# A change to a kernel

A Trainium2 kernel in raw Bass. Each change is traced through the code before it is run; then its result is given, and at the end why.

## The inputs

From the reference program:

~~~python
kernel_name = 'mk_flamingo_gated_d2_seqx_r8_06e8e5'
~~~

The reference program's inputs, by name, type and shape:

~~~text
x: float32 [32, 128, 128]
ctx_1024: float32 [32, 128, 128]
g_xattn: float32 [2]
g_ffn: float32 [2]
L0_xattn_Wq: float32 [128, 128]
L0_xattn_bq: float32 [128]
L0_xattn_Wk: float32 [128, 128]
L0_xattn_bk: float32 [128]
L0_xattn_Wv: float32 [128, 128]
L0_xattn_bv: float32 [128]
L0_xattn_Wo: float32 [128, 128]
L0_xattn_bo: float32 [128]
L0_ffn_Wg: float32 [128, 8]
L0_ffn_W1: float32 [8, 128, 256]
L0_ffn_W2: float32 [8, 256, 128]
L1_xattn_Wq: float32 [128, 128]
L1_xattn_Wkv: float32 [128, 256]
L1_ffn_gate_w: float32 [8, 128]
L1_ffn_w1: float32 [8, 128, 512]
L1_ffn_b1: float32 [8, 512]
L1_ffn_w2: float32 [8, 512, 128]
L1_ffn_b2: float32 [8, 128]
~~~

## The kernel

This version passes the check below. Parts that the changes do not touch are left out, as marked.

~~~python
from contextlib import ExitStack
import numpy as np
import concourse.bass as bass
from concourse import mybir
F32 = mybir.dt.float32
F16 = mybir.dt.float16
BF16 = mybir.dt.bfloat16
I32 = mybir.dt.int32
ALU = mybir.AluOpType
ACT = mybir.ActivationFunctionType
AX_X = mybir.AxisListType.X
P = 128
B = 32
D = 128
H = 16
HD = D // H
G = 4
J = 4
E = 8
T = B * P
PAIRS = B // 2
CAP = T // E
HID = (256, 512)
TILE = 256
TILES = (T // TILE + E - 1, 2 * T // TILE + E - 1)
REG = T + TILE
ROW = D + 4
PAD_ROW = 2 * T
LN_EPS = 1e-5
SHIFT = 16384.0
SCALE = (HD ** -0.5, D ** -0.5)
W1COLS = (HID[0], HID[1] + HID[1] // P)
WCOLS = (W1COLS[0] + HID[0], W1COLS[1] + HID[1] + D)
# ... lines 34 to 41 stand in the diff
    one = np.ones((P, 1))
    parts = [
        ("ident", p == q),
        ("before", p < q),
        ("ones", np.ones((P, P))),
        ("segment", one * (np.arange(E * B)[None, :] % B != 0)),
        ("expert_less_e", one * (np.arange(E)[None, :] - E)),
        ("expert_region", one * (np.arange(E)[None, :] * REG)),
        ("tile_steps", one * (np.arange(2 * E)[None, :] * TILE)),
        ("tile_index", one * np.arange(max(TILES))[None, :]),
        ("segment8", one * (np.arange(E)[None, :] >= 0)),
        ("same_expert", p % E == q % E),
        ("segment_e", one * (np.arange(NB * E)[None, :] % E != 0)),
        ("region_share", one * (np.arange(E)[None, :] * (REG // P))),
        ("place", 2 * p + np.arange(2)[None, :]),
    ]
    at, cols = {}, []
    n = 0
    for name, a in parts:
        a = np.asarray(a, np.float32) * np.ones((P, 1), np.float32)
        at[name] = (n, n + a.shape[1])
        n += a.shape[1]
        cols.append(a)
    tokens = (np.arange(B)[None, :] * P + p).astype(np.int32)
    digits = np.arange(1, CANDS + 1)[None, :] << (BITS * np.arange(ROUNDS - 1, -1, -1)[:, None])
    rows = np.concatenate([tokens, tokens + T, np.broadcast_to(digits.reshape(1, -1), (P, ROUNDS * CANDS))],
                          axis=1).astype(np.int32)
# ... lines 69 to 74 left out
class Chain:
    def __init__(self, engine, sem):
        self.engine, self.sem, self.before, self.n = engine, sem, 0, 0
# ... lines 78 to 82 left out
    def link(self, instruction):
        instruction.then_inc(self.sem, 1)
        self.n += 1
        self.engine.wait_ge(self.sem, self.before + self.n)
class Pair:
    def __init__(self, layer, quarter, r):
        self.r, self.u = r, r % 2
        self.n = quarter + (PAIRS // 4) * layer
# ... lines 91 to 94 left out
class Group:
    def __init__(self, k):
        self.k, self.v = k, k % 2
        self.first, pairs = GROUPS[k]
        self.last = self.first + pairs - 1
        self.b, self.n = 2 * self.first, 2 * pairs
# ... lines 101 to 107 left out
def program(nc, at, x_in, ctx_in, gates_in, wsq_in, wg_in, vec_in, w0_in, w1_in, const_in,
# ... lines 109 to 112 left out
    with ExitStack() as ctx:
# ... lines 114 to 117 left out
        N = sb("N", [P, B, ROW])
# ... lines 119 to 159 left out
        SHX = sb("SHX", [P, NB * E + NB])
        EXG = sb("EXG", [P, NB * E + NB])
        TOP = sb("TOP", [P, NB])
        SUMS = sb("SUMS", [P, NB])
        DEN = sb("DEN", [P, NB])
        W2 = sb("W2", [P, NB])
        MINUS_ONE = sb("MINUS_ONE", [P, NB])
        M12 = sb("M12", [P, NB * E])
        CUM = sb("CUM", [P, NB * E])
        SH2 = sb("SH2", [P, NB * E])
        CHOICE = sb("CHOICE", [P, 2, NB * E])
        PLACED = sb("PLACED", [P, 2, NB * E])
        MASKG = sb("MASKG", [P, 2, 1 + NB, E], BF16)
# ... lines 173 to 190 left out
        SLOT = sb("SLOT", [P, 2, B], I32)
# ... lines 192 to 205 left out
        ST, MB, PF, PG, PA, PO = bank[0:2], bank[2:4], bank[4], bank[5], bank[6], bank[7]
        (loaded, x_loaded, experts_loaded, cx0, cx1, x_stats, x_rstd, x_norm, front_t, front_kept, qk_done, hi_done, hl_done, v_done,
         v_kept, written0, written1, spread0, spread1, m_banks, m_read, m_t, m_split, shift0, shift1, s_banks, exp_done,
         av_done, av_kept, o_t, o_kept, ok_t, ok_kept, wo_done, x_new, x_bias, bias_done, n_stats, n_rstd, n_copied, n_t,
         n_kept, lg_done, lg_kept, dve_own, pool_own, act_own, set_dve, set_pool, shifted, exp_e,
         mask_ready, counted, ranked, tables_ready, copied, scattered, pads, xg0, xg1, xg2, w_loaded, w_kept, meta,
         xg_t, xg_kept, h_done, gelu_done, y_done, y_kept, sc0, sc1, sc2, sc3, yl0, yl1, yl2, yl3, combined, stored,
         settled, g_shift, g_exp, g_mask, g_rank, g_read, g_sum, g_slot, g_weight) = (
            ctx.enter_context(nc.semaphore(n)) for n in """loaded x_loaded experts_loaded cx0 cx1 x_stats x_rstd x_norm front_t
            front_kept qk_done hi_done hl_done v_done v_kept written0 written1 spread0 spread1 m_banks m_read m_t m_split
            shift0 shift1 s_banks exp_done av_done av_kept o_t o_kept ok_t ok_kept wo_done x_new x_bias bias_done
            n_stats n_rstd n_copied n_t n_kept lg_done lg_kept dve_own pool_own act_own set_dve set_pool
            shifted exp_e mask_ready counted ranked tables_ready copied scattered pads xg0 xg1 xg2 w_loaded w_kept
            meta xg_t xg_kept h_done gelu_done y_done y_kept sc0 sc1 sc2 sc3 yl0 yl1 yl2 yl3 combined stored settled
            g_shift g_exp g_mask g_rank g_read g_sum g_slot g_weight""".split())
        WRITTEN, SPREAD = (written0, written1), (spread0, spread1)
        SHF, CXS, XGS = (shift0, shift1), (cx0, cx1), (xg0, xg1, xg2)
        SC = (sc0, sc1, sc2, sc3)
        YL = (yl0, yl1, yl2, yl3)
        def before(count):
            return max(count, 0) if isinstance(count, int) else count
        def settle(engine):
            engine.sem_inc(settled, 1)
        def const(name):
            a, b = at[name]
            return CONST[:, a:b]
        ident = const("ident")
# ... lines 233 to 239 stand in the diff
        def group(layer, last):
            for k in range(len(GROUPS)):
                if layer == 1 and Group(k).last == last:
                    return Group(k)
        def tile_slots(layer, slot):
            n = TILES[layer]
            for i in range(-2, n + 1):
                slot(lambda d: Tile(layer, i + d) if 0 <= i + d < n else None)
        def batch(pair, c):
            return X[:, (pair.b + c) * D:(pair.b + c + 1) * D]
        def two(pair):
            return X[:, pair.b * D:(pair.b + 2) * D].rearrange("p (c d) -> p c d", c=2)
        block = ctx.enter_context(nc.Block())
        @block.sync
        def _(sp):
            loads = [(CONST[:, :], const_in),
                     (X[:, 0:FIRST * D].rearrange("p (b d) -> p b d", b=FIRST), x_in[0:FIRST].rearrange("b p d -> p b d")),
                     (WSQ[:, :, :], wsq_in), (GATES[:, :], gates_in), (WG[:, :, :], wg_in), (VEC[:, :], vec_in)]
            assert len(loads) == LOADS
            for to, of in loads:
                sp.dma_start(to, of).then_inc(loaded, 16)
            def padding(p):
                if p in (0, 1):
                    sp.dma_start(xs[p][E * REG:, :], pads_in[E * TILE:, :]).then_inc(pads, 16)
            def matrices(p):
                if 2 <= p < 2 + E:
                    cols = slice((p - 2) * WCOLS[1], (p - 1) * WCOLS[1])
                    sp.dma_start(WALL[:, cols], w1_in[:, cols]).then_inc(w_loaded, 16)
            def attention_slot(p, pair):
                if a := pair(0):
                    sp.wait_ge(m_split, a.g + 1)
                    for part in range(2):
                        sp.dma_start(QS[96 + part:97 + part, a.r, :, :].rearrange("o h (c q) -> o (h c) q", c=2),
                                     MH[:, a.u, part, :]).then_inc(SHF[a.u], 16)
                if r := pair(2):
                    sp.wait_ge(WRITTEN[r.u], 80 * (r.h + 1))
                    sp.wait_ge(set_pool, 6)
                    sp.wait_ge(s_banks, before(8 * (r.g - 3)))
# ... lines 278 to 282 left out
                if n := pair(4):
# ... lines 284 to 286 left out
                if f := pair(3):
                    sp.wait_ge(SPREAD[f.u], 80 * f.h)
                    def write(s, part, cols):
                        sp.dma_start(spread[f.u, :, :, s, :, cols].rearrange("g j d n -> (g j) d n"),
                                     HL[:, f.u, part, cols]).then_inc(WRITTEN[f.u], 16)
# ... lines 292 to 299 left out
            def expert_layer(layer):
# ... lines 301 to 317 left out
                for k in range(4):
                    b = slice(8 * k, 8 * k + 8)
                    y = ys[layer].rearrange("(b p) d -> p b d", p=P)
                    if layer == 0:
                        sp.dma_start(Y0[:, b, :], y[:, b, :]).then_inc(YL[k], 16)
                    else:
                        sp.dma_start(N[:, b, 0:D], y[:, B + 8 * k:B + 8 * k + 8, :]).then_inc(YL[k], 16)
                        sp.dma_start(N2[:, b, 0:D], y[:, b, :]).then_inc(YL[k], 16)
            pair_slots(0, attention_slot, padding)
            expert_layer(0)
            pair_slots(1, attention_slot, matrices)
            expert_layer(1)
            for k in range(4):
                sp.wait_ge(combined, 4 + k + 1)
                sp.dma_start(out[8 * k:8 * k + 8].rearrange("b p d -> p b d"),
                             X[:, 8 * k * D:(8 * k + 8) * D].rearrange("p (b d) -> p b d", b=8)).then_inc(stored, 16)
            sp.wait_ge(stored, 64)
        @block.gpsimd
        def _(pool):
            chain = Chain(pool, pool_own)
            nc.gpsimd.memset(KS[96:98, :, :, :], SHIFT).then_inc(set_pool, 1)
            pool.wait_ge(set_pool, 1)
            nc.gpsimd.memset(EXPO[:, :], -0.5).then_inc(set_pool, 1)
            pool.wait_ge(set_pool, 2)
            chain.link(nc.gpsimd.memset(MINUS_ONE[:, :], -1.0))
            for r in range(4):
                nc.gpsimd.memset(QS_N2[0:96, 2 * r * H * P:2 * (r + 1) * H * P].bitcast(F32), 0.0).then_inc(set_pool, 1)
                pool.wait_ge(set_pool, r + 3)
# ... lines 346 to 352 stand in the diff
                        chain.link(nc.gpsimd.tensor_scalar(out=VE[:, n.u, :], in0=MV[:, n.u, :, 1], scalar1=LN_EPS, scalar2=None, op0=ALU.add))
                        nc.gpsimd.tensor_tensor(out=RSTD[:, n.u, :], in0=VE[:, n.u, :], in1=EXPO[:, :], op=ALU.pow).then_inc(x_rstd, 1)
                    if n and layer == 0:
                        if n.p == 0:
                            pool.wait_ge(bias_done, 2)
# ... lines 358 to 369 stand in the diff
                        nc.gpsimd.tensor_scalar(out=MINUS[:, z.u, :], in0=MV_N[:, z.u, :, 0], scalar1=-1.0, scalar2=None, op0=ALU.mult)
                        chain.link(nc.gpsimd.tensor_scalar(out=VE_N[:, z.u, :], in0=MV_N[:, z.u, :, 1], scalar1=LN_EPS, scalar2=None, op0=ALU.add))
# ... lines 372 to 377 stand in the diff
                                        N[:, b, :], None).then_inc(scattered, 16)
            def weights(d):
                n = d.n
                pool.wait_ge(g_sum, d.k + 1)
                second = EXG[:, n * E:n * E + n]
                chain.link(nc.gpsimd.tensor_scalar(out=DEN[:, 0:n], in0=SUMS[:, 0:n], scalar1=1e-9, scalar2=1.0, op0=ALU.mult, op1=ALU.add))
                chain.link(nc.gpsimd.tensor_tensor(out=DEN[:, 0:n], in0=DEN[:, 0:n], in1=second, op=ALU.add))
# ... lines 385 to 399 stand in the diff
                    for b in range(B):
                        dispatch(0, 0, b)
                for i in range(TILES[layer]):
                    a = Tile(layer, i)
                    pool.wait_ge(y_kept, a.g + 1)
                    for c in range(2):
                        pool.indirect_dma_start(ys[layer][:, :], bass.IndirectOffsetOnAxis(ap=META_ROW[:, a.f, c:c + 1], axis=0),
                                                YS[:, a.f, c, :], None).then_inc(SC[a.f], 16)
            for layer in range(2):
                pair_slots(layer, attention_slot(layer))
                expert_layer(layer)
        @block.scalar
        def _(act):
            chain = Chain(act, act_own)
            act.wait_ge(loaded, 16 * LOADS)
            act.dma_start(X[:, FIRST * D:].rearrange("p (b d) -> p b d", b=B - FIRST),
                          x_in[FIRST:].rearrange("b p d -> p b d")).then_inc(x_loaded, 16)
            act.dma_start(ROWS[:, :], rows_in).then_inc(experts_loaded, 16)
            act.dma_start(WALL[:, 0:E * WCOLS[0]], w0_in).then_inc(experts_loaded, 16)
            nc.scalar.activation(GATES[:, :], GATES[:, :], ACT.Tanh).then_inc(act_own, 1)
            chain.n = 1
            def attention_slot(layer):
                def slot(p, pair):
                    r, f, a, b, z, y = pair(2), pair(3), pair(0), pair(-1), pair(-2), pair(-3)
                    def exponentials(x, i):
                        if x:
                            c, g = i // G, i % G
                            act.wait_ge(s_banks, 8 * x.g + i + 1)
                            if g == 0:
                                act.wait_ge(av_done, before(2 * x.g + c - 1))
                            nc.scalar.activation(PT[:, c, 4 * g:4 * g + 4, :].rearrange("p j q -> p (j q)"),
# ... lines 431 to 440 stand in the diff
                    exponentials(b, 6)
                    if y:
                        act.wait_ge(n_rstd, y.g + 1)
                        for c in range(2):
                            last = nc.scalar.activation(N[:, y.b + c, 0:D], batch(y, c), ACT.Identity,
                                                        scale=RSTD_N[:, y.u, c:c + 1], bias=OFFSET_N[:, y.u, c:c + 1])
                        last.then_inc(n_copied, 1)
                    exponentials(b, 7)
                    if r:
                        act.wait_ge(v_done, r.g + 1)
                        act.wait_ge(av_done, before(2 * (r.g - 3)))
                        nc.scalar.activation(values_of(r), PF[:, 0:256].rearrange("p (k e d) -> p k e d", e=2, d=HD),
                                             ACT.Copy).then_inc(v_kept, 1)
                    exponentials(a, 0)
                    if f:
                        act.wait_ge(qk_done, f.g + 1)
                        act.wait_ge(WRITTEN[f.u], 80 * f.h)
                        if layer == 0:
                            for k in range(2):
                                last = nc.scalar.activation(HL[:, f.u, 0, 256 * k:256 * k + 256], PG[:, 256 * k:256 * k + 256],
                                                            ACT.Identity, bias=VEC[:, D + k:D + k + 1])
                        else:
                            last = nc.scalar.activation(HL[:, f.u, 0, :], PG[:, :], ACT.Copy)
                        last.then_inc(hi_done, 1)
                    if z and layer == 0:
                        act.wait_ge(ok_t, z.g + 1)
# ... lines 467 to 472 stand in the diff
                        nc.scalar.activation(NT[:, :], PF[:, 256:512], ACT.Copy).then_inc(n_kept, 1)
                    exponentials(a, 2)
                    if b:
                        act.wait_ge(av_done, 2 * b.g + 2)
                        act.wait_ge(o_t, b.g)
                        nc.scalar.activation(OT[:, :], PA[:, :], ACT.Copy).then_inc(av_kept, 1)
                    exponentials(a, 3)
                    if y:
                        act.wait_ge(lg_done, y.g + 1)
                        nc.scalar.activation(LG[:, y.b * E:(y.b + 2) * E], PF[:, 256:256 + 2 * E], ACT.Copy).then_inc(lg_kept, 1)
                return slot
            def values_of(a):
                blocks = VA[:, a.r, :, :, :].rearrange("p c h w -> p (c h w)").rearrange("p (k e w) -> p k e w", e=4, w=2 * HD)
                return blocks[:, :, 0:4:3, 0:HD]
            def expert_layer(layer):
                if layer == 0:
                    act.wait_ge(shifted, 1)
                    nc.scalar.activation(PR[:, :, :], PR[:, :, :], ACT.Exp).then_inc(exp_e, 1)
                def slot(tile):
                    if a := tile(1):
                        act.wait_ge(xg_t, a.g + 1)
                        act.wait_ge(h_done, before(Tile(layer, a.i - 2).hb + a.banks) if a.i >= 2 else a.hb - a.i * a.banks)
                        nc.scalar.activation(XGT[:, a.u, :], bank[4 + a.u][:, 0:TILE], ACT.Copy).then_inc(xg_kept, 1)
                    if a := tile(0):
                        act.wait_ge(y_done, before(a.g - 1))
                        if layer == 0:
                            act.wait_ge(h_done, a.hb + 1)
# ... lines 500 to 513 left out
        def _(pe):
# ... lines 515 to 520 left out
            def attention_slot(layer):
                WQ, WK, WV = (WSQ[:, 4 * layer + k, :] for k in range(3))
                def slot(p, pair):
                    f, r, m, a, b, z, y = pair(3), pair(2), pair(1), pair(0), pair(-1), pair(-2), pair(-3)
                    def scores(x, i):
                        if x:
# ... lines 527 to 530 left out
                            nc.tensor.matmul(ST[i % 2][:, :].rearrange("p (j q) -> p j q", j=J),
                                             KS[0:98, x.r, g, c * P:(c + 1) * P],
                                             QS[0:98, x.r, J * g:J * g + J, c * P:(c + 1) * P],
                                             start=True, stop=True).then_inc(s_banks, 1)
# ... lines 535 to 547 left out
                    if a:
                        pe.wait_ge(m_read, 8 * a.g + 8)
                        pe.wait_ge(hl_done, r.g + 1 if r else PAIRS * (layer + 1))
# ... lines 551 to 570 left out
                            pe.wait_ge(lg_kept, y.g)
                        for c in range(2):
                            last = nc.tensor.matmul(PF[:, c * P:(c + 1) * P], CT[:, r.r, c * P:(c + 1) * P],
                                                    WV, start=True, stop=True)
                        last.then_inc(v_done, 1)
                    scores_for_maxima(3)
                    scores(b, 7)
                    if f:
                        pe.wait_ge(CXS[f.u], 16 * (f.h + 1))
                        pe.wait_ge(hl_done, f.g)
                        if a:
                            pe.wait_ge(m_split, a.g + 1)
                        nc.tensor.matmul(PG[:, 256:512], WK, CT[:, f.r, :], start=True, stop=True)
                        pe.wait_ge(front_kept, f.g + 1)
                        nc.tensor.matmul(PG[:, 0:256], WQ, XT[:, f.u, :], start=True, stop=True).then_inc(qk_done, 1)
                    if z and layer == 0:
                        pe.wait_ge(o_kept, z.g + 1)
                        for c in range(2):
                            last = transpose(PO[:, c * P:(c + 1) * P], OK[:, c * D:(c + 1) * D])
                        last.then_inc(ok_t, 1)
                    scores_for_maxima(4)
                    if y:
                        pe.wait_ge(n_copied, y.g + 1)
                        if r:
                            pe.wait_ge(v_kept, r.g + 1)
                        pe.wait_ge(lg_kept, y.g)
                        for c in range(2):
# ... lines 598 to 611 stand in the diff
                            last = nc.tensor.matmul(PO[:, 256 + c * P:256 + (c + 1) * P], OKT[:, c * P:(c + 1) * P],
                                                    WSQ[:, 3, :], start=True, stop=True)
                        last.then_inc(wo_done, 1)
                    scores_for_maxima(6)
                    scores(a, 2)
                    if y:
                        pe.wait_ge(n_kept, y.g + 1)
                        for c in range(2):
                            last = nc.tensor.matmul(PF[:, 256 + E * c:256 + E * c + E], NT[:, c * P:(c + 1) * P],
                                                    WG[:, layer, :], start=True, stop=True)
                        last.then_inc(lg_done, 1)
                    scores_for_maxima(7)
                    scores(a, 3)
                    if b:
                        pe.wait_ge(av_kept, b.g + 1)
                        if layer == 1:
# ... lines 628 to 634 stand in the diff
                        last.then_inc(o_t, 1)
                def rank_group(d):
                    n = d.n
                    to = PO[:, 0:n * E].rearrange("p (b e) -> p b e", e=E)
                    mask = MASKG[:, d.v, :, :]
                    nc.tensor.matmul(to, BEFORE[:, :], mask[:, 1:n + 1, :], start=True, stop=False)
                    nc.tensor.matmul(to, ONES[:, :], SHARE[:, :].unsqueeze(1).broadcast_to([P, n, E]), start=False, stop=False)
                    for k in range(n):
                        last = nc.tensor.matmul(to[:, k:, :], ONES[:, :],
                                                mask[:, k:k + 1, :].broadcast_to([P, n - k, E]), start=False, stop=(k == n - 1))
                    last.then_inc(g_rank, 1)
                def values(b, c):
                    pe.wait_ge(exp_done, 8 * b.g + 4 * c + 4)
                    if c == 0:
                        pe.wait_ge(v_kept, b.g + 1)
                        pe.wait_ge(av_kept, b.g)
                    for j in range(J):
                        for g in range(G):
                            last = nc.tensor.matmul(PA[32 * g:32 * g + 32, 256 * c + P * (j // 2):256 * c + P * (j // 2) + P],
                                                    VA[:, b.r, c, head(g, j), :], PT[:, c, J * g + j, :],
                                                    start=(j % 2 == 0), stop=(j % 2 == 1))
                    last.then_inc(av_done, 1)
                return slot
            def rank():
                nc.tensor.matmul(PF[:, 0:E * B], BEFORE[:, :], MASK[:, :, :].rearrange("p e b -> p (e b)"), start=True, stop=True)
                nc.tensor.matmul(PG[:, 0:E * B], ONES[:, :], MASK[:, :, :].rearrange("p e b -> p (e b)"), start=True,
                                 stop=True).then_inc(ranked, 1)
            def expert_layer(layer):
# ... lines 663 to 677 left out
                else:
                    pe.wait_ge(g_mask, len(GROUPS) + 1)
                    nc.tensor.matmul(PG[:, 0:E], ONES[:, :], MASKG[:, len(GROUPS) % 2, 0, :], start=True, stop=True).then_inc(ranked, 1)
# ... lines 681 to 713 left out
        def _(dve):
            V = nc.vector
            chain = Chain(dve, dve_own)
            link = chain.link
# ... lines 718 to 722 left out
            V.tensor_copy(BEFORE[:, :], const("before")).then_inc(set_dve, 1)
# ... lines 724 to 727 left out
            V.memset(N[:, :, D:ROW], 0.0).then_inc(set_dve, 1)
# ... lines 729 to 731 left out
            link(V.tensor_tensor(out=VEC[:, 0:D], in0=PO[:, 0:D], in1=VEC[:, 0:D], op=ALU.add))
            V.tensor_scalar(out=BIAS[:, :], in0=VEC[:, 0:D], scalar1=GATES[:, 0:1], scalar2=None,
                            op0=ALU.mult).then_inc(bias_done, 1)
            def stats(pair, tmp, mv):
                V.bn_stats(out=tmp[:, 0, :], in_=batch(pair, 0))
                link(V.bn_stats(out=tmp[:, 1, :], in_=batch(pair, 1)))
                V.bn_aggr(out=mv[:, 0, :], in_=tmp[:, 0, :])
                return V.bn_aggr(out=mv[:, 1, :], in_=tmp[:, 1, :])
            def choose(d, step):
# ... lines 741 to 745 left out
                mark = chain.mark
                chain.sync()
                if step == 0:
                    dve.wait_ge(lg_kept, PAIRS + d.last + 1)
                    mark(V.tensor_reduce(out=TOP[:, 0:n], in_=lg, op=ALU.max, axis=AX_X))
                if step == 1:
                    dve.wait_ge(g_exp, d.k)
                    mark(V.tensor_tensor(out=three(SHX), in0=lg, in1=over(TOP[:, 0:n]), op=ALU.subtract))
                if step == 2:
                    mark(V.tensor_scalar(out=M12[:, 0:w], in0=SHX[:, 0:w], scalar1=0.0, scalar2=None, op0=ALU.is_ge))
                if step == 3:
                    mark(V.tensor_tensor_scan(out=CUM[:, 0:w], data0=const("segment_e")[:, 0:w], data1=M12[:, 0:w], initial=0.0,
                                              op0=ALU.mult, op1=ALU.add))
                if step == 4:
                    mark(V.scalar_tensor_tensor(out=CHOICE[:, 0, 0:w], in0=CUM[:, 0:w], scalar=1.0, in1=M12[:, 0:w],
                                                op0=ALU.is_equal, op1=ALU.mult))
                if step == 5:
                    mark(V.scalar_tensor_tensor(out=SH2[:, 0:w], in0=CHOICE[:, 0, 0:w], scalar=-3e38, in1=SHX[:, 0:w],
                                                op0=ALU.mult, op1=ALU.add))
                if step == 6:
                    V.tensor_reduce(out=SHX[:, w:w + n], in_=three(SH2), op=ALU.max, axis=AX_X).then_inc(g_shift, 1)
                if step == 7:
                    dve.wait_ge(g_shift, d.k + 1)
                    mark(V.tensor_tensor(out=three(M12), in0=three(SH2), in1=over(SHX[:, w:w + n]), op=ALU.is_ge))
                if step == 8:
                    mark(V.tensor_tensor_scan(out=CUM[:, 0:w], data0=const("segment_e")[:, 0:w], data1=M12[:, 0:w], initial=0.0,
                                              op0=ALU.mult, op1=ALU.add))
                if step == 9:
                    mark(V.scalar_tensor_tensor(out=CHOICE[:, 1, 0:w], in0=CUM[:, 0:w], scalar=1.0, in1=M12[:, 0:w],
                                                op0=ALU.is_equal, op1=ALU.mult))
                if step == 10:
                    V.tensor_tensor(out=MASKG[:, d.v, 1:n + 1, :], in0=three(CHOICE[:, 0]), in1=three(CHOICE[:, 1]),
                                    op=ALU.add).then_inc(g_mask, 1)
                if step == 11:
                    dve.wait_ge(g_mask, d.k + 1)
                    dve.wait_ge(g_rank, d.k)
                    total = V.tensor_reduce(out=MASKG[:, 1 - d.v, 0, :], in_=MASKG[:, d.v, 0:n + 1, :].rearrange("p b e -> p e b"),
                                            op=ALU.add, axis=AX_X)
                    if d.k < len(GROUPS) - 1:
                        mark(total)
                    else:
                        total.then_inc(g_mask, 1)
                if step == 12:
                    dve.wait_ge(g_exp, d.k + 1)
                    dve.wait_ge(g_weight, d.k)
                    V.tensor_reduce(out=SUMS[:, 0:n], in_=three(EXG), op=ALU.add, axis=AX_X).then_inc(g_sum, 1)
                if step == 13:
                    dve.wait_ge(g_rank, d.k + 1)
                    V.tensor_tensor(out=PLACED[:, :, 0:w], in0=CHOICE[:, :, 0:w], in1=PO[:, 0:w].unsqueeze(1).broadcast_to([P, 2, w]),
                                    op=ALU.mult).then_inc(g_read, 1)
                if step == 14:
# ... lines 797 to 810 stand in the diff
                            c, g = i // G, i % G
                            if i == 0:
                                dve.wait_ge(m_t, before(m.g - 1))
                            dve.wait_ge(m_banks, 8 * m.g + i + 1)
                            V.tensor_reduce(out=MX[:, m.u, 2 * J * g + c:2 * J * (g + 1):2],
                                            in_=MB[i % 2][:, :].rearrange("p (j k) -> p j k", j=J),
                                            op=ALU.max, axis=AX_X).then_inc(m_read, 1)
                    maxima(0)
                    if a:
                        dve.wait_ge(m_t, a.g + 1)
                        dve.wait_ge(SHF[a.u], 32 * a.h)
                        top = PG[0:32, 256:256 + P]
                        link(V.tensor_scalar(out=MH[:, a.u, 0, :], in0=top, scalar1=-1.0 / SHIFT, scalar2=None, op0=ALU.mult))
                        V.scalar_tensor_tensor(out=MH[:, a.u, 1, :], in0=top, scalar=-1.0 / SHIFT,
                                               in1=MH[:, a.u, 0, :], op0=ALU.mult, op1=ALU.subtract).then_inc(m_split, 1)
                    routing(0)
                    maxima(1)
                    if n:
                        dve.wait_ge(x_norm, before(n.g - 1))
                        dve.wait_ge(x_stats, n.g)
                        stats(n, STATS, MV[:, n.u]).then_inc(x_stats, 1)
                    routing(1)
                    maxima(2)
                    if z:
                        dve.wait_ge(o_t, z.g + 1)
                        dve.wait_ge(x_new, z.g)
                        if layer == 0:
                            dve.wait_ge(ok_t, z.g)
                        o = PO[:, :].rearrange("p (h w) -> p h w", w=2 * HD)
                        link(V.reciprocal(RC[:, :], o[:, :, HD]))
                        V.tensor_tensor(out=OK[:, :].rearrange("p (h d) -> p h d", d=HD), in0=o[:, :, 0:HD],
                                        in1=RC[:, :].unsqueeze(2).broadcast_to([P, 2 * H, HD]), op=ALU.mult).then_inc(o_kept, 1)
                    routing(2)
                    maxima(3)
                    if n:
                        dve.wait_ge(x_rstd, n.g + 1)
                        dve.wait_ge(front_t, before(n.g - 1))
                        for c in range(2):
                            last = V.tensor_scalar(out=XN[:, n.u, c * D:(c + 1) * D], in0=batch(n, c), scalar1=MV[:, n.u, c, 0:1],
                                                   scalar2=RSTD[:, n.u, c:c + 1], op0=ALU.subtract, op1=ALU.mult)
                        last.then_inc(x_norm, 1)
                    routing(3)
                    maxima(4)
                    routing(4)
                    maxima(5)
                    if f:
                        dve.wait_ge(hi_done, f.g + 1)
                        if layer == 0:
                            for k in range(2):
                                last = V.scalar_tensor_tensor(out=HL[:, f.u, 1, 256 * k:256 * k + 256], in0=PG[:, 256 * k:256 * k + 256],
                                                              scalar=VEC[:, D + k:D + k + 1],
                                                              in1=HL[:, f.u, 0, 256 * k:256 * k + 256], op0=ALU.add, op1=ALU.subtract)
                        else:
                            last = V.tensor_tensor(out=HL[:, f.u, 1, :], in0=PG[:, :], in1=HL[:, f.u, 0, :], op=ALU.subtract)
# ... lines 865 to 870 stand in the diff
                            dve.wait_ge(x_bias, z.p + 1)
                            V.scalar_tensor_tensor(out=two(z).rearrange("p c d -> p (c d)"), in0=PO[:, 256:512], scalar=GATES[:, 0:1],
                                                   in1=two(z).rearrange("p c d -> p (c d)"), op0=ALU.mult, op1=ALU.add).then_inc(x_new, 1)
                        else:
# ... lines 875 to 881 stand in the diff
                        dve.wait_ge(n_stats, z.g)
                        dve.wait_ge(n_copied, before(z.g - 1))
                        stats(z, STATS_N, MV_N[:, z.u]).then_inc(n_stats, 1)
                    routing(7)
                return slot
            def over_b(x):
                return x.unsqueeze(2).broadcast_to([P, E, B])
            def over_e(x):
                return x.unsqueeze(1).broadcast_to([P, E, B])
            def by_row(x):
                return x.rearrange("p e b -> p b e")
            def tt(out, a, b, op):
                link(V.tensor_tensor(out=out, in0=a, in1=b, op=op))
            def ts(out, a, s1, op0, s2=None, op1=None):
                link(V.tensor_scalar(out=out, in0=a, scalar1=s1, scalar2=s2, op0=op0, **({"op1": op1} if op1 else {})))
            def reduce(out, a, op):
                link(V.tensor_reduce(out=out, in_=a, op=op, axis=AX_X))
            pr = PR[:, :, :].rearrange("p b e -> p e b")
            ra, rb, rk, oh = RA[:, :, :], RB[:, :, :], RK[:, :, :], OH[:, :, :]
            sm = [SM[:, k, :] for k in range(8)]
            ex = [EX[:, k, :] for k in range(8)]
            less = over_b(const("expert_less_e"))
            def first_best(values, best, to):
                reduce(best, by_row(values), ALU.max)
                tt(rb, values, over_e(best), ALU.is_ge)
                tt(rb, rb, less, ALU.mult)
                reduce(sm[7], by_row(rb), ALU.min)
                tt(to, less, over_e(sm[7]), ALU.is_equal)
            def ranks(n):
                dve.wait_ge(ranked, n)
                link(V.tensor_tensor_scan(out=rk.rearrange("p e b -> p (e b)"), data0=const("segment"), data1=PG[:, 0:E * B],
                                          initial=0.0, op0=ALU.mult, op1=ALU.add))
                link(V.tensor_copy(ex[1], RK[:, :, B - 1]))
                tt(rk.rearrange("p e b -> p (e b)"), rk.rearrange("p e b -> p (e b)"), PG[:, 0:E * B], ALU.subtract)
                tt(rk.rearrange("p e b -> p (e b)"), rk.rearrange("p e b -> p (e b)"), PF[:, 0:E * B], ALU.add)
            def slot_of(choice, k):
                tt(rb, choice, rk, ALU.mult)
                reduce(sm[6], by_row(rb), ALU.add)
                link(V.tensor_copy(SLOT[:, k, :], sm[6]))
            def tables(layer):
                n = TILES[layer]
                link(V.tensor_copy(CNTI[:, :], ex[1]))
# ... lines 924 to 927 left out
                link(V.tensor_tensor_scan(out=ex[3], data0=const("segment8"), data1=ex[2], initial=0.0,
# ... lines 929 to 951 left out
                link(V.tensor_copy(TBL[:, 0, 0:n], tv[0]))
                link(V.tensor_copy(STARTF[:, 0:n], tv[0]))
# ... lines 954 to 960 left out
            def probabilities(layer):
                dve.wait_ge(lg_kept, PAIRS * (layer + 1))
# ... lines 963 to 968 left out
                link(V.reciprocal(sm[1], sm[0]))
                tt(PR[:, :, :], PR[:, :, :], sm[1].unsqueeze(2).broadcast_to([P, B, E]), ALU.mult)
            def fill(buffer, k, weight):
                link(V.tensor_copy(buffer[:, :, D], ROWS[:, k * B:(k + 1) * B]))
                link(V.tensor_copy(buffer[:, :, D + 1], weight))
            def route_by_experts():
# ... lines 975 to 977 left out
                link(V.tensor_copy(CAND[:, :], digit[:, 0, :]))
                link(V.memset(best, 0.0))
                dve.wait_ge(counted, 1)
                link(V.tensor_copy(PRT[:, :], PF[:, 0:B * E]))
                for t in range(ROUNDS):
# ... lines 983 to 987 left out
                    link(V.scalar_tensor_tensor(out=BEST[:, 0:CANDS], in0=PO[:, 0:CANDS], scalar=float(CAP),
# ... lines 989 to 996 left out
                link(V.tensor_copy(thr, PF[:, 0:E]))
                tt(ra, pr, over_b(thr), ALU.is_gt)
                tt(oh, pr, over_b(thr), ALU.is_equal)
                link(V.tensor_copy(MASK[:, :, :], oh))
# ... lines 1001 to 1017 left out
                fill(N, 0, sm[3])
            def expert_layer(layer):
                if layer == 0:
                    probabilities(layer)
                    dve.wait_ge(experts_loaded, 32)
                    dve.wait_ge(n_copied, PAIRS)
                    route_by_experts()
                    link(V.tensor_copy(ex[6], ex[1]))
                    V.tensor_copy(ex[7], ex[6]).then_inc(copied, 1)
                else:
                    dve.wait_ge(ranked, 3)
                    link(V.tensor_copy(ex[1], PG[:, 0:E]))
# ... lines 1030 to 1033 left out
                def slot(tile):
# ... lines 1035 to 1040 left out
                    if a := tile(1):
# ... lines 1042 to 1048 left out
                        else:
                            dve.wait_ge(meta, a.g)
                            is_first, is_second, w1, w2 = (PICK[:, k, :] for k in range(4))
                            link(V.scalar_tensor_tensor(out=is_first, in0=row[:, :, D + 3], scalar=STARTF[:, a.i:a.i + 1],
                                                        in1=const("place"), op0=ALU.subtract, op1=ALU.is_equal))
                            V.tensor_tensor(out=w1, in0=is_first, in1=row[:, :, D + 1], op=ALU.mult)
                            link(V.tensor_scalar(out=is_second, in0=is_first, scalar1=-1.0, scalar2=1.0, op0=ALU.mult, op1=ALU.add))
                            V.scalar_tensor_tensor(out=META_ROW[:, a.f, :], in0=is_second, scalar=float(T), in1=row[:, :, D],
                                                   op0=ALU.mult, op1=ALU.add)
                            link(V.tensor_tensor(out=w2, in0=is_second, in1=row[:, :, D + 2], op=ALU.mult))
                            V.tensor_tensor(out=META_W[:, a.f, :], in0=w1, in1=w2, op=ALU.add).then_inc(meta, 1)
                    if a := tile(-1):
# ... lines 1061 to 1063 left out
                        if layer == 1:
                            r = dve.value_load(TBL[0:1, 1, a.i:a.i + 1], min_val=0, max_val=(E - 1) * W)
                            link(V.tensor_tensor(out=YS[:, a.f, :, :], in0=y,
# ... lines 1067 to 1073 left out
            def combine(layer, k):
# ... lines 1075 to 1077 left out
                if layer == 1:
                    link(V.tensor_tensor(out=N2[:, rows, 0:D], in0=N2[:, rows, 0:D], in1=N[:, rows, 0:D], op=ALU.add))
# ... lines 1080 to 1131 left out
~~~

## The check

Each version is built for the chip and then run in the instruction-level simulator with its race detector on. The run must end, and the outputs must be finite and agree with the reference within bounds. A version can fail by a data race, a semaphore race, a deadlock, NaN or inf, wrong values, a read of memory that it has not written, or a refusal by the build. The simulator fills memory that was never written with NaN and refuses most reads of bytes that still belong to an earlier tile.

## Change 1, to the kernel above

~~~diff
--- before.py
+++ after.py
@@ -34,8 +34,8 @@
 BITS = 2
 CANDS = 2 ** BITS - 1
 ROUNDS = 30 // BITS
-GROUPS = ((0, 4), (4, 4), (8, 4), (12, 2), (14, 2))
-NB = 8
+GROUPS = ((0, 3), (3, 3), (6, 3), (9, 3), (12, 2), (14, 2))
+NB = 6
 def constants():
     p = np.arange(P)[:, None]
     q = np.arange(P)[None, :]
@@ -233,7 +233,7 @@
         LOADS = 6
         FIRST = B // 4
         def pair_slots(layer, slot, entering=None):
-            for p in range(-4, PAIRS + (3, 6)[layer]):
+            for p in range(-4, PAIRS + (3, 5)[layer]):
                 if entering:
                     entering(p)
                 slot(p, lambda d: Pair(layer, (p + d) // 4, (p + d) % 4) if 0 <= p + d < PAIRS else None)
@@ -346,7 +346,11 @@
             pool.wait_ge(loaded, 16 * LOADS)
             def attention_slot(layer):
                 def slot(p, pair):
-                    n, z = pair(4), pair(-2)
+                    n, a, z = pair(4), pair(0), pair(-2)
+                    todo = stores(p) if layer == 1 else []
+                    if layer == 1 and a:
+                        for k, b in todo[0:1]:
+                            dispatch(1, k, b)
                     if n:
                         pool.wait_ge(x_stats, n.g + 1)
                         pool.wait_ge(x_norm, before(n.g - 1))
@@ -358,12 +362,10 @@
                         pool.wait_ge(x_norm, n.g + 1)
                         nc.gpsimd.tensor_tensor(out=two(n), in0=two(n), in1=BIAS[:, :].unsqueeze(1).broadcast_to([P, 2, D]),
                                                 op=ALU.add).then_inc(x_bias, 1)
-                    for k in range(len(GROUPS)):
-                        d = Group(k)
-                        if layer == 1 and 6 <= p - d.last <= 9:
-                            placed(d, p)
-                    if d := group(layer, p - 5):
-                        weights(d)
+                    if layer == 1 and a:
+                        for unit, (k, b) in zip((3, 4, 5, 6), todo[1:]):
+                            pool.wait_ge(s_banks, 8 * a.g - 4 + unit + 1)
+                            dispatch(1, k, b)
                     if z:
                         pool.wait_ge(n_stats, z.g + 1)
                         pool.wait_ge(n_copied, before(z.g - 1))
@@ -372,6 +374,11 @@
                         chain.link(nc.gpsimd.tensor_tensor(out=RSTD_N[:, z.u, :], in0=VE_N[:, z.u, :], in1=EXPO[:, :], op=ALU.pow))
                         nc.gpsimd.tensor_tensor(out=OFFSET_N[:, z.u, :], in0=MINUS[:, z.u, :], in1=RSTD_N[:, z.u, :],
                                                 op=ALU.mult).then_inc(n_rstd, 1)
+                    if d := group(layer, p - 4):
+                        weights(d)
+                    if not a:
+                        for k, b in todo:
+                            dispatch(1, k, b)
                 return slot
             def dispatch(layer, k, b):
                 pool.indirect_dma_start(xs[layer][:, :], bass.IndirectOffsetOnAxis(ap=SLOT[:, k, b:b + 1], axis=0),
@@ -385,15 +392,18 @@
                 chain.link(nc.gpsimd.tensor_tensor(out=N[:, d.b:d.b + n, D + 1], in0=DEN[:, 0:n], in1=MINUS_ONE[:, 0:n], op=ALU.pow))
                 nc.gpsimd.tensor_tensor(out=N[:, d.b:d.b + n, D + 2], in0=N[:, d.b:d.b + n, D + 1], in1=second,
                                         op=ALU.mult).then_inc(g_weight, 1)
-            def placed(d, p):
-                turn = p - d.last - 6
-                if turn == 0:
-                    pool.wait_ge(g_slot, d.k + 1)
-                    pool.wait_ge(g_weight, d.k + 1)
-                    chain.link(nc.gpsimd.tensor_copy(N[:, d.b:d.b + d.n, D + 3], SLOT[:, 0, d.b:d.b + d.n]))
-                shares = (0, 5, 9, 13, 16) if d.n == 8 else (0, 8, 8, 8, 8)
-                for i in range(shares[turn], shares[turn + 1]):
-                    dispatch(1, i % 2, d.b + i // 2)
+                pool.wait_ge(g_slot, d.k + 1)
+                pool.wait_ge(g_weight, d.k + 1)
+                chain.link(nc.gpsimd.tensor_copy(N[:, d.b:d.b + n, D + 3], SLOT[:, 0, d.b:d.b + n]))
+            def stores(p):
+                for k in range(len(GROUPS)):
+                    d = Group(k)
+                    turn = p - d.last - 5
+                    if turn in (0, 1, 2):
+                        count = 2 * d.n
+                        ends = (0, count // 3, 2 * count // 3, count) if d.n == 6 else (0, count, count, count)
+                        return [(i % 2, d.b + i // 2) for i in range(ends[turn], ends[turn + 1])]
+                return []
             def expert_layer(layer):
                 if layer == 0:
                     pool.wait_ge(copied, 1)
@@ -431,10 +441,6 @@
                                                  ST[i % 2][:, :], ACT.Exp, scale=SCALE[layer]).then_inc(exp_done, 1)
                     exponentials(b, 4)
                     exponentials(b, 5)
-                    if d := group(layer, p - 5):
-                        act.wait_ge(g_shift, d.k + 1)
-                        act.wait_ge(g_weight, d.k)
-                        nc.scalar.activation(EXG[:, 0:d.n * (E + 1)], SHX[:, 0:d.n * (E + 1)], ACT.Exp).then_inc(g_exp, 1)
                     if f:
                         act.wait_ge(front_t, f.g + 1)
                         nc.scalar.activation(XT[:, f.u, :], PF[:, 0:256], ACT.Copy).then_inc(front_kept, 1)
@@ -467,6 +473,10 @@
                         act.wait_ge(wo_done, z.g)
                         nc.scalar.activation(OKT[:, :], PO[:, 0:256], ACT.Copy).then_inc(ok_kept, 1)
                     exponentials(a, 1)
+                    if d := group(layer, p - 4):
+                        act.wait_ge(g_shift, d.k + 1)
+                        act.wait_ge(g_weight, d.k)
+                        nc.scalar.activation(EXG[:, 0:d.n * (E + 1)], SHX[:, 0:d.n * (E + 1)], ACT.Exp).then_inc(g_exp, 1)
                     if y:
                         act.wait_ge(n_t, y.g + 1)
                         act.wait_ge(lg_done, y.g)
@@ -598,14 +608,14 @@
                             last = transpose(PF[:, 256 + c * P:256 + (c + 1) * P], N[:, y.b + c, 0:D])
                         last.then_inc(n_t, 1)
                     scores(a, 0)
-                    if d := group(layer, p - 5):
-                        pe.wait_ge(g_mask, d.k + 1)
-                        pe.wait_ge(o_kept, z.g + 1 if z else 2 * PAIRS)
-                        rank_group(d)
                     scores_for_maxima(5)
                     scores(a, 1)
                     if b:
                         values(b, 1)
+                    if d := group(layer, p - 4):
+                        pe.wait_ge(g_mask, d.k + 1)
+                        pe.wait_ge(o_kept, z.g + 1 if z else 2 * PAIRS)
+                        rank_group(d)
                     if z and layer == 0:
                         pe.wait_ge(ok_kept, z.g + 1)
                         for c in range(2):
@@ -628,7 +638,7 @@
                             pe.wait_ge(o_kept, b.g)
                         elif z:
                             pe.wait_ge(x_new, z.g + 1)
-                        if d := group(layer, p - 5):
+                        if d := group(layer, p - 4):
                             pe.wait_ge(g_read, d.k + 1)
                         for k in range(4):
                             last = transpose(PO[:, k * P:(k + 1) * P], OT[:, k * P:(k + 1) * P])
@@ -797,14 +807,13 @@
                     dve.wait_ge(g_read, d.k + 1)
                     V.tensor_reduce(out=SLOT[:, :, d.b:d.b + n], in_=PLACED[:, :, 0:w].rearrange("p k (b e) -> p k b e", e=E),
                                     op=ALU.add, axis=AX_X).then_inc(g_slot, 1)
-            STEPS = (((0,), (1,), (), (2,), (3, 4, 5), (), (6,), (7,)), ((8,), (9, 10), (11,), (), (12,), (), (13,), (14,)))
+            STEPS = ((0,), (1, 2), (3, 4), (5, 6), (7, 8, 9, 10), (11,), (13,), (14, 12))
             def attention_slot(layer):
                 def slot(p, pair):
                     def routing(u):
-                        for part in range(2):
-                            if d := group(layer, p - 4 - part):
-                                for step in STEPS[part][u]:
-                                    choose(d, step)
+                        if d := group(layer, p - 4):
+                            for step in STEPS[u]:
+                                choose(d, step)
                     m, a, b, z, f, n = pair(1), pair(0), pair(-1), pair(-2), pair(3), pair(4)
                     def maxima(i):
                         if m:
@@ -865,6 +874,7 @@
                         last.then_inc(hl_done, 1)
                     routing(5)
                     maxima(6)
+                    routing(6)
                     if z:
                         if layer == 0:
                             dve.wait_ge(wo_done, z.g + 1)
@@ -875,7 +885,6 @@
                             dve.wait_ge(o_kept, z.g + 1)
                             V.scalar_tensor_tensor(out=two(z).rearrange("p c d -> p (c d)"), in0=OK[:, :], scalar=GATES[:, 1:2],
                                                    in1=two(z).rearrange("p c d -> p (c d)"), op0=ALU.mult, op1=ALU.add).then_inc(x_new, 1)
-                    routing(6)
                     maxima(7)
                     if z:
                         dve.wait_ge(x_new, z.g + 1)
~~~

### Trace

1. Hunks in order.
   - GROUPS becomes six groups, NB 8 to 6. This sizes SHX, EXG, M12, CUM, MASKG, PLACED and segment_e.
   - `pair_slots`: layer 1 ends at PAIRS+5 instead of +6.
   - gpsimd slot: adds `a` and `todo = stores(p)`, with dispatches at the slot's start, after the n part (waiting on s_banks), or at the end when `a` is absent. `placed` calls go.
   - `weights(d)` moves to `group(layer, p - 4)`, after the z part.
   - `weights` gains the g_slot and g_weight waits and the N column D+3 copy. `placed` is replaced by `stores`.
   - scalar: the EXG exponential moves to p-4, after `exponentials(a, 1)`.
   - tensor: `rank_group` moves to p-4, after `values(b, 1)`, in PO. The g_read wait is keyed to p-4.
   - vector: STEPS becomes one table of eight entries, `routing` uses p-4, and `routing(6)` moves before the x_new block.

2. Sizes. Three pairs give n = 6 and w = 48. SHX needs n*E+n = 54 = NB*E+NB. MASKG needs 1+6 rows. segment_e has 48 columns. PO[:, 0:48] lies within one 2 KiB bank. GROUPS covers pairs 0-2, 3-5, 6-8, 9-11, 12-13, 14-15, which is all 16. All shapes fit.

3. Routing slots. The `last` values are 2, 5, 8, 11, 13, 15, so choose, rank, exp and weights run at p = 6, 9, 12, 15, 17, 19. `range(-4, 21)` reaches p = 20, so all six groups are routed. STEPS holds 0,1,2,3,4,5,6,7,8,9,10,11,13,14,12, so all fifteen steps appear once.

4. Could the vector order break a dependence? Step 12 needs `g_exp`, which scalar gives after `exponentials(a, 1)`. That in turn waits g_shift, incremented by step 6 in routing(3). Step 13 in routing(6) waits g_rank from the tensor engine. The tensor engine waits g_mask from step 10 in routing(4), and before that needs only exp_done and scores work. maxima(6) is issued by the tensor engine after `rank_group`, and vector reaches routing(6) only after it. No vector work past routing(4) gates `rank_group` except the previous slot's, or this slot's earlier `o_kept` from z. The order is satisfiable.

5. PO bank. `rank_group` writes PO after `o_kept` for z, so the vector read `o = PO[:, :]` is finished. The later transposes wait `g_read, d.k + 1`. Vector's step 13 reads PO after g_rank. In layer 1 the x_new block reads OK, not PO, so moving routing(6) ahead of it adds no conflict. That closes the bank question.

6. gpsimd waits. At p = 8, a is pair 8 and `todo` has four items: one goes first, three wait s_banks at 8*a.g, 8*a.g+1 and 8*a.g+2. Those are the previous pair's last scores and the first two of this pair, issued by the tensor engine in this slot. In layer 1 the n part before them supplies x_rstd first, so vector is not starved. The weights tail waits `g_sum` and `g_slot` from routing(7), after vector's n_stats, and the z part supplies n_rstd before it. No cycle shows.

7. Data of a dispatch. N[:, b, D+1..D+3] is written in `weights` at p = last+4. The tail waits g_weight, then `chain.link` waits for the D+3 copy, so the DMA issued from p = last+5 sees landed bytes. SLOT is covered by the g_slot wait. Columns 0:D were copied by scalar by p = last+3, before lg_kept, which step 0 waits for. Ordered.

8. Does `stores` cover every group? `turn = p - d.last - 5`, and the loop returns at the first k whose turn is in (0, 1, 2).
   - k=0: p = 7, 8, 9, items 0-3, 4-7, 8-11 (count 12).
   - k=1: p = 10, 11, 12.
   - k=2: p = 13, 14, 15.
   - k=3 (last 11): p = 16, 17, 18.
   - k=4 (last 13): p = 18, 19, 20, with ends (0, 8, 8, 8), so all eight items belong to turn 0, at p = 18.
   - k=5 (last 15): turn 0 at p = 20, likewise all eight.

9. Run p = 18. k=0 gives turn 11, k=1 gives 8, k=2 gives 5, k=3 gives 18-11-5 = 2. That is accepted and its four items are returned. k=4's turn 0 is never looked at. At p = 19, k=3 gives 3 and k=4 gives 1, so range(8, 8) is empty and [] is returned. At p = 20, k=4 gives 2, range(8, 8) is empty, and `return` leaves before k=5, whose turn is 0. No slot p = 21 exists. So batches 24-27 and 28-31 are never dispatched in layer 1.

10. Does another line send them? `for b in range(B): dispatch(0, 0, b)` serves layer 0 only. The removed `placed` loop ran over every k separately and handled such overlaps, and nothing replaces that. Pool slots with no `a` issue exactly `todo`.

11. Count. Each dispatch does `.then_inc(scattered, 16)`. Layer 0 gives 32*16 = 512. Layer 1 should give 64*16 = 1024, total 1536. Now layer 1 issues 12*4 = 48, that is 768, total 1280. The wait on `scattered` ahead of the xs[1] loads stands in left-out lines, so its value cannot be quoted. The xs rows are read by loads that must follow all dispatches, since experts' regions receive tokens from every batch. `scattered` is the only semaphore a dispatch raises. A wait for the complete layer 1 count would stay 256 short.

12. If no complete wait existed, the loads would take xs[1] rows that no dispatch wrote, and the tail tokens' y rows would be missing, giving unwritten reads or NaN. A passing version with no such wait would race its last scatters, because here their completion is known from the full `scattered` count; the Trainium skill's DMA page says, of a DMA that reads what another wrote, to wait on the first DMA's completion semaphore. The complete wait is therefore well supported.

13. Forecast. The sure fault is `stores` dropping groups 4 and 5, sixteen scatters, on every schedule. It is met at the layer 1 expert loads: the scattered wait never reaches its value and the run hangs. Unwritten reads are the lesser alternative, and the remaining moved pieces hold.

Verdict before the run: it deadlocks (chance of passing: 3 in 100).

### Result

The version deadlocked.

~~~text
DeadlockException: Deadlock detected!
simulate(): machine quiescent with 5 timeline(s) still parked — deadlock:
  Core 0: SP is stuck at I-1401 (EventSemaphore, just before kernel.py:313): scattered (Sem156) is 1280 and must be >= 1536. Everything found on this core that adds to it has run; PL I-2999 (DMACopy, kernel.py:384) is the last in program order.
  Core 0: PL is stuck at I-3014 (RegisterMove, just before kernel.py:416): y_kept (Sem169) is 23 and must be >= 24. DVE I-15173 (TensorScalarPtr, kernel.py:1079) would add 1, but comes 39 instructions after I-15089, where DVE is stuck; 38 more instructions would add to it.
  Core 0: DVE is stuck at I-15089 (EventSemaphore, just before kernel.py:1061): xg2 (Sem160) is 112 and must be >= 128. SP I-1415 (DMACopy, kernel.py:314) would add 16, but comes 5 instructions after I-1401, where SP is stuck; 12 more instructions would add to it.
  Core 0: ACT is stuck at I-4699 (EventSemaphore, just before kernel.py:505): xg_t (Sem164) is 23 and must be >= 24. PE I-10147 (Matmult, kernel.py:530) would add 1, but comes 2 instructions after I-10145, where PE is stuck; 38 more instructions would add to it.
  Core 0: PE is stuck at I-10145 (EventSemaphore, just before kernel.py:530): xg2 (Sem160) is 112 and must be >= 128. SP I-1415 (DMACopy, kernel.py:314) would add 16, but comes 5 instructions after I-1401, where SP is stuck; 12 more instructions would add to it.
~~~

## Trying a fix

Step 9 found it, with the count in step 11. SP at I-1401 sees `scattered` at 1280 where 1536 is required: the 256 missing are sixteen dispatches at 16 each, groups 4 and 5. PL, DVE, ACT and PE stall behind SP's loads. `stores` must gather every group's share.

~~~diff
--- before.py
+++ after.py
@@ -397,4 +397,5 @@
                 chain.link(nc.gpsimd.tensor_copy(N[:, d.b:d.b + n, D + 3], SLOT[:, 0, d.b:d.b + n]))
             def stores(p):
+                due = []
                 for k in range(len(GROUPS)):
                     d = Group(k)
@@ -403,6 +404,6 @@
                         count = 2 * d.n
                         ends = (0, count // 3, 2 * count // 3, count) if d.n == 6 else (0, count, count, count)
-                        return [(i % 2, d.b + i // 2) for i in range(ends[turn], ends[turn + 1])]
-                return []
+                        due += [(i % 2, d.b + i // 2) for i in range(ends[turn], ends[turn + 1])]
+                return due
             def expert_layer(layer):
                 if layer == 0:
~~~

At p = 18 the list holds four items of group 3 and eight of group 4; at p = 20 it holds eight of group 5. All three lists follow their `weights` call. Neither slot has `a`, so no item is cut by the `zip`, and `scattered` reaches 512 + 1024 = 1536. Through p = 15 at most four items fall due, which the one plus four places hold. The new risk is a race or wrong value in the last expert tiles and the combine, which the hang hid. Chance of passing: 91 in 100.

The patched version passed the check.

The run confirms that with every due share gathered the program ends, passes the race detector and matches the reference; the patched version was not run on a chip. The patch cures the fault: it issues the sixteen missing scatters and loosens no wait. It gives up no part of the change and adds no wait. The moved routing, ranking and exponential hunks were run only together, so none is proven alone.

## Why change 1 failed

The deciding rule is the code's arithmetic: a wait for at least a count passes only if the instructions that are issued add up to it, and a scatter that is never issued adds nothing. The Trainium skill's page on debugging hangs lists unsatisfiable semaphore waits as a cause, so a chip would hang too. Before the change, the Pool loop tested each group separately and called `placed(d, p)` for each that was due, so overlapping windows lost nothing.

The trace in hindsight. The forecast was right. Steps 8, 9 and 11 decided it, and the run bore out their numbers.

Step 4 is false in part: before `rank_group` the tensor engine "needs only exp_done and scores work". Printed lines ahead of it also wait on `m_read`, `m_split`, `hl_done`, `front_kept`, `n_copied` and `lg_kept`. The conclusion survives, because the patched version passed with the same order.

Steps 11 and 12 inferred the full wait, whose line is left out. The message settles it, so step 12's case of unwritten reads does not arise. The moved routing, exponential and ranking pieces stand unchanged in the patched version.

To carry over. When a scheduling loop over groups becomes a helper that returns the first match, tabulate every group's window with its real, unequal sizes. Then compare the number of issued increments with what the final wait needs.
